# A change to a kernel

A Trainium2 kernel in Tile for eight cores. Each change is traced through the code before it is run; then its result is given, and at the end why.

## The reference

~~~python
import numpy as np
import jax
import jax.numpy as jnp
def _softmax(x, axis=-1):
    return jax.nn.softmax(x, axis=axis)
def _gelu(x):
    return jax.nn.gelu(x, approximate=True)
def _silu(x):
    return jax.nn.silu(x)
def _sigmoid(x):
    return jax.nn.sigmoid(x)
def _layernorm(x, axis=-1, eps=1e-05):
    m = jnp.mean(x, axis=axis, keepdims=True)
    v = jnp.var(x, axis=axis, keepdims=True)
    return (x - m) / jnp.sqrt(v + eps)
def _scatter_add(tgt, idx, src, axis=0):
    return tgt.at[idx].add(src)
def _segment_sum(src, seg, n):
    return jax.ops.segment_sum(src, seg, n)
kernel_name = 'mk_prb_d1_jaxref_r8_150ec5'
def setup_float32(seed: int=0):
    np.random.seed(seed)
    _w = jnp.asarray
    def _L0_attn_setup():
        import jax, jax.numpy as jnp
        import numpy as np
        B, S, D, H = (2, 128, 128, 16)
        DK = D // H
        DE = D // 8
        SCALE = 1.0 / float(np.sqrt(DK))
        def _reference_tuple_inner(X, Wq, Wk, Wv, Wo, We):
            b, s, d = X.shape
            h, dk = (H, d // H)
            ctx = X @ We.T
            influence = jnp.einsum('bqe,bke->bqk', ctx, ctx)
            def heads(W):
                return (X @ W.T).reshape(b, s, h, dk).transpose(0, 2, 1, 3)
            Q, K, V = (heads(Wq), heads(Wk), heads(Wv))
            scores = jnp.einsum('bhqd,bhkd->bhqk', Q, K) * SCALE + 0.1 * influence[:, None]
            attn = jax.nn.softmax(scores, axis=-1)
            out = jnp.einsum('bhqk,bhkd->bhqd', attn, V)
            out = out.transpose(0, 2, 1, 3).reshape(b, s, d) @ Wo.T
            return (out, attn)
        key = jax.random.key(0)
        ks = jax.random.split(key, 6)
        p = lambda k, shape: jax.random.normal(k, shape, dtype=jnp.float32) * 0.02
        return {'X': jax.random.normal(ks[0], (B, S, D), dtype=jnp.float32), 'Wq': p(ks[1], (D, D)), 'Wk': p(ks[2], (D, D)), 'Wv': p(ks[3], (D, D)), 'Wo': p(ks[4], (D, D)), 'We': p(ks[5], (DE, D))}
    _L0_attn_in = _L0_attn_setup()
    def _L0_ffn_setup():
        import jax, jax.numpy as jnp
        import numpy as np
        NUM_EXPERTS = 8
        TOP_K = 2
        key = jax.random.key(0)
        ks = jax.random.split(key, 6)
        B, S, D, F = (2, 256, 128, 512)
        E = NUM_EXPERTS
        sd = 1.0 / np.sqrt(D)
        sf = 1.0 / np.sqrt(F)
        return {'x': jax.random.normal(ks[0], (B, S, D), dtype=jnp.float32), 'gate_w': jax.random.normal(ks[1], (E, D), dtype=jnp.float32) * sd, 'w1': jax.random.uniform(ks[2], (F, E, D), dtype=jnp.float32, minval=-sd, maxval=sd), 'b1': jax.random.uniform(ks[3], (E, F), dtype=jnp.float32, minval=-sd, maxval=sd), 'w2': jax.random.uniform(ks[4], (D, E, F), dtype=jnp.float32, minval=-sf, maxval=sf), 'b2': jax.random.uniform(ks[5], (E, D), dtype=jnp.float32, minval=-sf, maxval=sf)}
    _L0_ffn_in = _L0_ffn_setup()
    _d = {'L0_attn_X': _L0_attn_in['X'], 'L0_attn_Wq': _L0_attn_in['Wq'], 'L0_attn_Wk': _L0_attn_in['Wk'], 'L0_attn_Wv': _L0_attn_in['Wv'], 'L0_attn_Wo': _L0_attn_in['Wo'], 'L0_attn_We': _L0_attn_in['We'], 'L0_ffn_gate_w': _L0_ffn_in['gate_w'], 'L0_ffn_w1': _L0_ffn_in['w1'], 'L0_ffn_b1': _L0_ffn_in['b1'], 'L0_ffn_w2': _L0_ffn_in['w2'], 'L0_ffn_b2': _L0_ffn_in['b2']}
    _x0 = _d['L0_attn_X']
    _d['L0_attn_X'] = jax.random.normal(jax.random.fold_in(jax.random.key(0), 1), (32, 256, 128), dtype=_x0.dtype)
    del _x0
    return _d
def reference_float32(L0_attn_X, L0_attn_Wq, L0_attn_Wk, L0_attn_Wv, L0_attn_Wo, L0_attn_We, L0_ffn_gate_w, L0_ffn_w1, L0_ffn_b1, L0_ffn_w2, L0_ffn_b2):
    def _L0_attn_ref(X, Wq, Wk, Wv, Wo, We):
        import jax, jax.numpy as jnp
        import numpy as np
        B, S, D, H = (2, 128, 128, 16)
        DK = D // H
        DE = D // 8
        SCALE = 1.0 / float(np.sqrt(DK))
        def _reference_tuple_inner(X, Wq, Wk, Wv, Wo, We):
            b, s, d = X.shape
            h, dk = (H, d // H)
            ctx = X @ We.T
            influence = jnp.einsum('bqe,bke->bqk', ctx, ctx)
            def heads(W):
                return (X @ W.T).reshape(b, s, h, dk).transpose(0, 2, 1, 3)
            Q, K, V = (heads(Wq), heads(Wk), heads(Wv))
            scores = jnp.einsum('bhqd,bhkd->bhqk', Q, K) * SCALE + 0.1 * influence[:, None]
            attn = jax.nn.softmax(scores, axis=-1)
            out = jnp.einsum('bhqk,bhkd->bhqd', attn, V)
            out = out.transpose(0, 2, 1, 3).reshape(b, s, d) @ Wo.T
            return (out, attn)
        return _reference_tuple_inner(X, Wq, Wk, Wv, Wo, We)[0]
    def _L0_ffn_ref(x, gate_w, w1, b1, w2, b2):
        import jax, jax.numpy as jnp
        import numpy as np
        NUM_EXPERTS = 8
        TOP_K = 2
        logits = jnp.einsum('bsd,ed->bse', x, gate_w)
        probs = jax.nn.softmax(logits, axis=-1)
        topk_probs, topk_idx = jax.lax.top_k(probs, TOP_K)
        oh = jax.nn.one_hot(topk_idx, NUM_EXPERTS, dtype=x.dtype)
        h = jnp.einsum('bsd,fed,bske->bskf', x, w1, oh)
        h = h + jnp.take(b1, topk_idx, axis=0)
        h = jax.nn.gelu(h)
        y = jnp.einsum('bskf,def,bske->bskd', h, w2, oh)
        y = y + jnp.take(b2, topk_idx, axis=0)
        out = jnp.sum(y * topk_probs[..., None], axis=-2)
        return out
    x = L0_attn_X
    xn = _layernorm(x, axis=-1)
    x = x + _L0_attn_ref(xn, L0_attn_Wq, L0_attn_Wk, L0_attn_Wv, L0_attn_Wo, L0_attn_We) + _L0_ffn_ref(xn, L0_ffn_gate_w, L0_ffn_w1, L0_ffn_b1, L0_ffn_w2, L0_ffn_b2)
    return x
_drawn_inputs = setup_float32
def setup_float32(seed=0):
    import zlib
    import numpy as np
    out = dict(_drawn_inputs(seed))
    spreads = {}
    factors = {'L0_attn_Wq': 8.0,
     'L0_attn_Wk': 8.0,
     'L0_attn_Wv': 8.0,
     'L0_attn_Wo': 8.0,
     'L0_attn_We': 8.0,
     'L0_ffn_b1': 6.983,
     'L0_ffn_b2': 4.924}
    for name, (base, spread) in spreads.items():
        noise = np.random.default_rng([zlib.crc32(name.encode()), seed]).standard_normal(out[name].shape)
        drawn = base * np.exp(spread * noise) if base else spread * noise
        out[name] = jnp.asarray(drawn.astype(out[name].dtype))
    for name, factor in factors.items():
        out[name] = (out[name] * factor).astype(out[name].dtype)
    return out
def setup_inputs():
    return {k: jnp.asarray(v).astype(jnp.bfloat16) for k, v in setup_float32(0).items()}
def reference(**inputs):
    out = reference_float32(**{k: v.astype(jnp.float32) for k, v in inputs.items()})
    return jax.tree.map(lambda v: v.astype(jnp.bfloat16), out)
~~~

## The kernel

This version passes the check below.

~~~python
import concourse.bass as bass
import concourse.tile as tile
from concourse import mybir
from concourse.libnrt import ArmIdentity
from concourse.kernels.custom_comms.operand import get_peer_info
BF = mybir.dt.bfloat16
F32 = mybir.dt.float32
U32 = mybir.dt.uint32
ALU = mybir.AluOpType
ACT = mybir.ActivationFunctionType
AX = mybir.AxisListType
ENG = mybir.EngineType
NB, S, D, H, DK, DE = 4, 256, 128, 16, 8, 16
NT = NB * S // 128
E, F = 8, 512
SCALE = 1.0 / (DK ** 0.5)
HT = NT // 2
CAP = 192
NSC = CAP * E // 128
EW = 2 * F
FAR = 1 << 20
PASSES = 3
ROW = D + 2 + 2 * E
DEN = (1e-25, 1e30)
NG = 16
def input_shard_spec():
    ax = ("core_a", "core_b", "hbm")
    return {"L0_attn_X": (ax, None, None), "L0_ffn_w1": (None, ax, None),
            "L0_ffn_w2": (None, ax, None), "L0_ffn_b1": (ax, None)}
def kernel(tc, ins, outs):
    nc = tc.nc
    out = outs[0]
    X = ins["L0_attn_X"]
    phys = {ArmIdentity(i, n=128).logical: ArmIdentity(i, n=128).pa for i in range(128)}
    with (
        tc.sbuf_pool(name="const", bufs=1) as cp,
        tc.sbuf_pool(name="work", bufs=3) as wp,
        tc.sbuf_pool(name="probs", bufs=6) as pp,
        tc.tile_pool(name="dram", bufs=1, space=bass.MemoryType.DRAM) as dp,
        tc.psum_pool(name="ps_s", bufs=3) as ps_s,
        tc.psum_pool(name="ps_m", bufs=1) as ps_m,
    ):
        wall = cp.tile([128, E, EW], BF, name="wall")
        every = cp.tile([128, 8, NB, 2 * D], BF, name="every")
        av_full = ps_m.tile([128, 512], F32, name="av_full")
        av_bank = av_full[:, 0:2 * H * (DK + 1)].rearrange("p (q h r) -> p q h r", q=2, h=H)
        misc = ps_m.tile([128, 512], F32, name="misc")
        def scratch(dt=F32):
            return misc[:] if dt == F32 else misc[:].bitcast(BF)
        def pair_of_banks():
            t = ps_s.tile([128, 2, 512], F32, name="hd", tag="sp")
            return t[:, 0, :], t[:, 1, :]
        with tc.collective(replica_groups=[list(range(8))], shared_outs=[wall[:], every[:]], sems=3) as cc:
          with tc.manual_schedule(engines={ENG.Activation, ENG.PE}):
            x_sb = cp.tile([128, NT, D], BF, name="x_sb")
            Xv = X[:, :, :].rearrange("b (p t) d -> p b (t d)", t=2)
            xb = x_sb[:].rearrange("p (b t) d -> p b (t d)", t=2)
            wnat = cp.tile([128, 4, D], BF, name="wnat")
            wegn = cp.tile([24, D], BF, name="wegn")
            w1n = cp.tile([128, 4, D], BF, name="w1n")
            w2n = cp.tile([128, F], BF, name="w2n")
            mine = cp.tile([128, EW], BF, name="mine")
            b2n = cp.tile([E, D], BF, name="b2n")
            nc.sync.dma_start(out=xb[:, 0:2, :], in_=Xv[:, 0:2, :])
            nc.scalar.dma_start(out=wnat[:, 1, :], in_=ins["L0_attn_Wk"][:, :])
            nc.sync.dma_start(out=wnat[:, 0, :], in_=ins["L0_attn_Wq"][:, :])
            nc.scalar.dma_start(out=wegn[0:16, :], in_=ins["L0_attn_We"][:, :])
            nc.sync.dma_start(out=xb[:, 2:4, :], in_=Xv[:, 2:4, :])
            nc.sync.dma_start(out=wegn[16:24, :], in_=ins["L0_ffn_gate_w"][:, :])
            nc.sync.dma_start(out=w1n[:], in_=ins["L0_ffn_w1"][:, :, :].rearrange("(c p) e d -> p (c e) d", p=128))
            nc.sync.dma_start(out=w2n[:], in_=ins["L0_ffn_w2"][:, :, :].rearrange("d e f -> d (e f)"))
            nc.sync.dma_start(out=mine[127:128, 0:F], in_=ins["L0_ffn_b1"][:, :])
            nc.sync.dma_start(out=wnat[:, 2, :], in_=ins["L0_attn_Wv"][:, :])
            nc.sync.dma_start(out=wnat[:, 3, :], in_=ins["L0_attn_Wo"][:, :])
            nc.sync.dma_start(out=b2n[:], in_=ins["L0_ffn_b2"][:, :])
            epsb = cp.tile([128, 1], F32, name="epsb")
            nc.vector.memset(epsb[:], 1e-5)
            warm = cp.tile([128, 1], F32, name="warm")
            nc.scalar.activation(out=warm[:], in_=epsb[:], func=ACT.Sqrt)
            aq = cp.tile([128, H, 32], BF, name="aq")
            ak = cp.tile([128, H, 32], BF, name="ak")
            nc.vector.memset(aq[:], 0.0)
            nc.vector.memset(ak[:], 0.0)
            zt = cp.tile([128, NSC * ROW // 2], F32, name="zt")
            nc.vector.memset(zt[:], 0.0)
            Xs = [dp.tile([128 * NSC, ROW // 2], F32, name=f"Xs{h}") for h in range(2)]
            xn = cp.tile([128, NT, ROW], BF, name="xn")
            xnf = xn[:].bitcast(F32)
            for h in range(2):
                nc.sync.dma_start(out=Xs[h][:, :].rearrange("(p s) d -> p (s d)", p=128), in_=zt[:])
            ident = cp.tile([128, 128], BF, name="ident")
            nc.gpsimd.memset(ident[:], 1.0)
            nc.gpsimd.affine_select(out=ident[:], in_=ident[:], pattern=[[-1, 128]], compare_op=ALU.is_equal,
                                    fill=0.0, base=0, channel_multiplier=1)
            ones = cp.tile([128, 128], BF, name="ones")
            nc.gpsimd.memset(ones[:], 1.0)
            iota8 = cp.tile([128, E], F32, name="iota8")
            nc.gpsimd.iota(iota8[:], pattern=[[1, E]], base=0, channel_multiplier=0, allow_small_or_imprecise_dtypes=True)
            su = cp.tile([128, 128], BF, name="su")
            nc.gpsimd.affine_select(out=su[:], in_=ones[:], pattern=[[1, 128]], compare_op=ALU.is_gt,
                                    fill=0.0, base=0, channel_multiplier=-1)
            ce = cp.tile([128, 2, E], F32, name="ce")
            ce4 = ce[:].rearrange("p r (i j) -> p r i j", j=2)
            nc.gpsimd.iota(ce4[:, 0, :, :], pattern=[[3, E // 2], [1, 2]], base=0, channel_multiplier=0, allow_small_or_imprecise_dtypes=True)
            nc.gpsimd.iota(ce4[:, 1, :, :], pattern=[[0, E // 2], [64 * NSC - 1, 2]], base=2 - 128 * NSC, channel_multiplier=0,
                           allow_small_or_imprecise_dtypes=True)
            nc.gpsimd.iota(xnf[:, :, D // 2:D // 2 + 1].rearrange("p (h t) o -> p h (t o)", h=2), pattern=[[0, 2], [128, HT]], base=-256,
                           channel_multiplier=1, allow_small_or_imprecise_dtypes=True)
            tokc = cp.tile([128, HT * 128], BF, name="tokc")
            nc.gpsimd.iota(tokc[:], pattern=[[1, HT * 128]], base=-256, channel_multiplier=0, allow_small_or_imprecise_dtypes=True)
            off = cp.tile([128, 2 * (PASSES - 1), NT], F32, name="off")
            nc.gpsimd.memset(off[:], -4096.0)
            for h in range(2):
                for p in range(PASSES - 1):
                    nc.gpsimd.memset(off[:, h * (PASSES - 1) + p, h * HT:h * HT + HT], float(-CAP * (p + 1)))
            vaug = cp.tile([128, NT, H, DK + 1], BF, name="vaug")
            nc.gpsimd.memset(vaug[:, :, :, DK:DK + 1], 1.0)
            vflat = vaug[:].rearrange("p t h r -> p (t h r)")
            gT = cp.tile([128, E], BF, name="gT")
            wvT = cp.tile([128, D], BF, name="wvT")
            woT = cp.tile([128, D], BF, name="woT")
            hd = [pair_of_banks() for _ in range(3)]
            tw = scratch(BF)
            nc.tensor.transpose(tw[:, 0:128], wnat[:, 1, :], ident[:])
            nc.tensor.transpose(tw[:, 256:280], wegn[:], ident[0:24, 0:24])
            nc.tensor.transpose(tw[:, 128:256], wnat[:, 0, :], ident[:])
            web = tw[:, 256:256 + DE].unsqueeze(1).to_broadcast([128, H, DE])
            st = cp.tile([128, NT, 6], F32, name="st")
            mv = cp.tile([128, NT, 2], F32, name="mv")
            rstd = cp.tile([128, NT], F32, name="rstd")
            xnT = cp.tile([128, NT, 128], BF, name="xnT")
            def emit_st(t0, t1):
                for t in range(t0, t1):
                    nc.vector.bn_stats(out=st[:, t, :], in_=x_sb[:, t, :])
            def emit_ag(t0, t1):
                for t in range(t0, t1):
                    nc.vector.bn_aggr(out=mv[:, t, :], in_=st[:, t, :])
                sl = slice(t0, t1)
                nc.scalar.activation(out=rstd[:, sl], in_=mv[:, sl, 1], func=ACT.Sqrt, bias=epsb[:])
            def emit_norm(t0, t1):
                sl = slice(t0, t1)
                nc.vector.reciprocal(out=rstd[:, sl], in_=rstd[:, sl])
                for t in range(t0, t1):
                    nc.vector.tensor_scalar(out=xn[:, t, 0:D], in0=x_sb[:, t, :], scalar1=mv[:, t, 0:1],
                                            scalar2=rstd[:, t:t + 1], op0=ALU.subtract, op1=ALU.mult)
            def emit_xt(t0, t1, bank):
                tp = bank.bitcast(BF)
                for t in range(t0, t1):
                    nc.tensor.transpose(tp[:, (t - t0) * 128:(t - t0) * 128 + 128], xn[:, t, 0:D], ident[:])
                return lambda: nc.vector.tensor_copy(out=xnT[:, t0:t1, :].rearrange("p t q -> p (t q)"), in_=tp[:, 0:128 * (t1 - t0)])
            qk = cp.tile([128, NG, 2, S], BF, name="qk")
            def emit_qk(n, kbank=None, act=False):
                b, g = divmod(n, 4)
                rhs = xnT[:, 2 * b:2 * b + 2, :].rearrange("p t q -> p (t q)")
                qp = scratch().rearrange("p (i q) -> p i q", i=2)
                kp = qp[:, 0, :] if kbank is None else kbank[:, 0:S]
                for o, w in ((kp, ak), (qp[:, 1, :], aq)):
                    nc.tensor.matmul(o, lhsT=w[:, 4 * g:4 * g + 4, :].rearrange("p h r -> p (h r)"), rhs=rhs, start=True, stop=True)
                if act:
                    return lambda: nc.scalar.copy(out=qk[:, n, :, :], in_=qp)
                if kbank is None:
                    nc.vector.tensor_copy(out=qk[:, n, :, :], in_=qp)
                else:
                    nc.scalar.copy(out=qk[:, n, 0, :], in_=kp)
                    nc.vector.tensor_copy(out=qk[:, n, 1, :], in_=qp[:, 1, :])
            pts = {}
            def emit_s(n):
                sps = [ps_s.tile([128, 2, 2, S], F32, name="sp") for _ in range(2)]
                for kt in range(2):
                    for j in range(4):
                        nc.tensor.matmul(sps[j // 2][:, j % 2, kt, :], lhsT=qk[32 * j:32 * j + 32, n, 0, kt * 128:kt * 128 + 128],
                                         rhs=qk[32 * j:32 * j + 32, n, 1, :], start=True, stop=True)
                for jp in range(2):
                    pt = pp.tile([128, 2, 2, S], BF, name="pt")
                    pts[2 * n + jp] = (pt, sps[jp])
            def emit_exp(u):
                pt, sp = pts[u]
                nc.scalar.activation(out=pt[:], in_=sp[:], func=ACT.Exp, scale=SCALE)
            rc = cp.tile([128, NB, 2, H], F32, name="rc")
            on = cp.tile([128, NB, 2, H, DK], BF, name="on")
            def emit_av(u):
                n, jp = divmod(u, 2)
                b, g = divmod(n, 4)
                pt, _ = pts.pop(u)
                for jj in range(2):
                    h = 4 * g + jp * 2 + jj
                    for qt in range(2):
                        for kt in range(2):
                            nc.tensor.matmul(av_bank[:, qt, h, :], lhsT=pt[:, jj, kt, qt * 128:qt * 128 + 128],
                                             rhs=vaug[:, 2 * b + kt, h, :], start=(kt == 0), stop=(kt == 1))
                if u % 8 == 7:
                    emit_on(b)
            def emit_on(b):
                nc.vector.reciprocal(out=rc[:, b, :, :], in_=av_bank[:, :, :, DK])
                nc.vector.tensor_tensor(out=on[:, b, :, :, :], in0=av_bank[:, :, :, 0:DK],
                                        in1=rc[:, b, :, :].unsqueeze(3).to_broadcast([128, 2, H, DK]), op=ALU.mult)
            ot = cp.tile([128, NB, 2 * 128], BF, name="ot")
            def emit_fin1(b):
                ps = scratch(BF)
                for qt in range(2):
                    nc.tensor.transpose(ps[:, qt * 128:qt * 128 + 128], on[:, b, qt, :, :].rearrange("p h r -> p (h r)"), ident[:])
                nc.vector.tensor_copy(out=ot[:, b, :], in_=ps[:, 0:256])
            fins = [av_full[:].rearrange("p (t d) -> p t d", d=D), misc[:].rearrange("p (t d) -> p t d", d=D)]
            def emit_wo(h):
                for t in range(HT):
                    nc.tensor.matmul(fins[h][:, t, :], lhsT=ot[:, 2 * h + t // 2, (t % 2) * 128:(t % 2) * 128 + 128], rhs=woT[:], start=False, stop=False)
                    nc.tensor.matmul(fins[h][:, t, :], lhsT=gateT[:, h * HT + t, :], rhs=b2n[:], start=False, stop=(h == 0 and t == HT - 1))
            def emit_v(hf):
                vp = scratch().rearrange("p (t h r) -> p t h r", t=4, h=H)
                for i in range(4):
                    nc.tensor.matmul(vp[:, i, :, :], lhsT=xnT[:, 4 * hf + i, :], rhs=wvT[:], start=True, stop=True)
                nc.vector.tensor_copy(out=vaug[:, 4 * hf:4 * hf + 4, :, 0:DK], in_=vp)
            head = tc.manual_schedule(engines={ENG.DVE})
            head.__enter__()
            emit_st(0, 2)
            emit_ag(0, 2)
            emit_st(2, 4)
            emit_norm(0, 2)
            nc.scalar.copy(out=ak[:, :, 0:DK], in_=tw[:, 0:128].rearrange("p (h r) -> p h r", h=H))
            nc.scalar.copy(out=ak[:, :, DK:DK + DE], in_=web)
            nc.scalar.copy(out=aq[:, :, 0:DK], in_=tw[:, 128:256].rearrange("p (h r) -> p h r", h=H))
            nc.scalar.mul(out=aq[:, :, DK:DK + DE], in_=web, mul=0.1 / SCALE)
            nc.scalar.copy(out=gT[:], in_=tw[:, 256 + DE:256 + DE + E])
            ev = emit_xt(0, 2, hd[0][0])
            emit_st(4, 6)
            ev()
            emit_st(6, 8)
            emit_ag(2, 8)
            emit_qk(0, hd[1][0])
            nc.scalar.activation(out=warm[:], in_=epsb[:], func=ACT.Exp)
            emit_s(0)
            emit_norm(2, 8)
            ev = emit_qk(1, act=True)
            emit_xt(2, 4, hd[2][0])()
            emit_xt(4, 8, hd[2][1])()
            emit_exp(0)
            ev()
            emit_exp(1)
            av_flat = av_full
            lg_ps = av_flat[:, 0:NT * E].rearrange("p (t e) -> p t e", e=E)
            for t in range(NT):
                nc.tensor.matmul(lg_ps[:, t, :], lhsT=xnT[:, t, :], rhs=gT[:], start=True, stop=True)
            lg = cp.tile([128, NT, E], F32, name="lg")
            nc.vector.tensor_copy(out=lg[:], in_=lg_ps)
            w1d = cp.tile([128, 4, D], BF, name="w1d")
            nc.gpsimd.tensor_tensor(out=w1d[:], in0=w1n[:], in1=w1n[:, :, D - 1:D].to_broadcast([128, 4, D]), op=ALU.subtract)
            def emit_expert_weights():
                t1 = scratch(BF)
                for c in range(4):
                    nc.tensor.transpose(t1[:, c * 128:c * 128 + 128], w1d[:, c, :], ident[:])
                for c in range(4):
                    nc.tensor.transpose(t1[:, F + c * 128:F + c * 128 + 128], w2n[:, c * 128:c * 128 + 128], ident[:])
                nc.vector.tensor_copy(out=mine[0:127, 0:F], in_=t1[0:127, 0:F])
                nc.vector.tensor_copy(out=mine[:, F:EW], in_=t1[:, F:EW])
                cc.remote_dma_broadcast_einops(wall[:], mine[:], remote_sem=cc.sems[0], repeat="R p f -> S p R f")
                cc.wait_inc(cc.sems[0], 16, acquire=[wall[:]])
            def emit_wvo():
                tv = av_flat[:, 64:192].bitcast(BF)
                nc.tensor.transpose(tv[:, 0:128], wnat[:, 2, :], ident[:])
                nc.tensor.transpose(tv[:, 128:256], wnat[:, 3, :], ident[:])
                def ev():
                    nc.vector.tensor_copy(out=wvT[:], in_=tv[:, 0:128])
                    nc.vector.tensor_copy(out=woT[:], in_=tv[:, 128:256])
                return ev
            emit_s(1)
            ev_wvo = emit_wvo()
            ev = emit_qk(2, act=True)
            emit_exp(2)
            ev()
            mx = cp.tile([128, NT, 8], F32, name="mx")
            mi = cp.tile([128, NT, 8], U32, name="mi")
            for t in range(NT):
                nc.vector.max(out=mx[:, t, :], in_=lg[:, t, :])
            for t in range(NT):
                nc.vector.max_index(out=mi[:, t, :], in_max=mx[:, t, :], in_values=lg[:, t, :])
            ev_wvo()
            mif = cp.tile([128, 2, NT], F32, name="mif")
            nc.vector.tensor_copy(out=mif[:].rearrange("p k t -> p t k"), in_=mi[:, :, 0:2])
            oh = cp.tile([128, 2, NT, E], BF, name="oh")
            nc.vector.tensor_tensor(out=oh[:].rearrange("p k t e -> p (k t) e"),
                                    in0=iota8[:].unsqueeze(1).to_broadcast([128, 2 * NT, E]),
                                    in1=mif[:].rearrange("p k t -> p (k t)").unsqueeze(2).to_broadcast([128, 2 * NT, E]), op=ALU.is_equal)
            ms = cp.tile([128, 2, HT, E], BF, name="ms")
            nc.vector.tensor_tensor(out=ms[:].rearrange("p h t e -> p (h t) e"), in0=oh[:, 0, :, :], in1=oh[:, 1, :, :], op=ALU.add)
            emit_v(0)
            ex = cp.tile([128, NT, E], F32, name="ex")
            nc.vector.tensor_tensor(out=ex[:], in0=mx[:], in1=mx[:, :, 0:1].to_broadcast([128, NT, E]), op=ALU.subtract)
            idx = cp.tile([128, 2, NT], U32, name="idx")
            xs = [cp.tile([128, NSC, ROW // 2], F32, name=f"xs{h}") for h in range(2)]
            rk, q, q1, q2 = (cp.tile([128, NT, E], F32, name=f"rows{i}") for i in range(4))
            qm = cp.tile([128, 2, NT, E], F32, name="qm")
            def emit_rows(r, q, ix):
                bc = [128, NT, E]
                nc.vector.scalar_tensor_tensor(out=q[:], in0=r[:], scalar=float(NSC), in1=ce[:, 0:1, :].to_broadcast(bc), op0=ALU.mult, op1=ALU.add)
                nc.vector.scalar_tensor_tensor(out=q1[:], in0=r[:], scalar=128.0, in1=ce[:, 1:2, :].to_broadcast(bc), op0=ALU.is_ge, op1=ALU.mult)
                nc.vector.tensor_scalar(out=q2[:], in0=r[:], scalar1=float(CAP), scalar2=float(FAR), op0=ALU.is_ge, op1=ALU.mult)
                nc.vector.tensor_tensor(out=q[:], in0=q[:], in1=q1[:], op=ALU.add)
                nc.vector.tensor_tensor(out=q[:], in0=q[:], in1=q2[:], op=ALU.add)
                for k in range(2):
                    nc.vector.tensor_tensor(out=qm[:, k, :, :], in0=oh[:, k, :, :], in1=q[:], op=ALU.mult)
                with nc.allow_low_precision("slot rows are integers, exact in every format used"):
                    nc.vector.tensor_reduce(out=ix[:], in_=qm[:], axis=AX.X, op=ALU.add)
            def emit_scatter(tiles, ix, dst, xt):
                scs = []
                for t in tiles:
                    for k in range(2):
                        i = nc.gpsimd.indirect_dma_start(out=dst[:, :], out_offset=bass.IndirectOffsetOnAxis(ap=ix[:, k, t:t + 1], axis=0),
                                                         in_=xnf[:, t, :], in_offset=None, oob_is_err=False)
                        for p in scs:
                            tc.declare_no_dep(i.ins, p.ins, reason="slots of different assignments are different rows")
                        scs.append(i)
                nc.sync.dma_start(out=xt[:].rearrange("p s d -> p (s d)"), in_=dst[:, :].rearrange("(p s) d -> p (s d)", p=128))
            def emit_route():
                pf = av_flat[:, 0:NT * E].rearrange("p (h t e) -> p h t e", h=2, e=E)
                nc.tensor.matmul(pf, lhsT=su[:], rhs=ms[:], start=True, stop=False)
                for tt in range(HT - 1):
                    n = HT - 1 - tt
                    nc.tensor.matmul(pf[:, :, tt + 1:HT, :], lhsT=ones[:], rhs=ms[:, :, tt:tt + 1, :].to_broadcast([128, 2, n, E]),
                                     start=False, stop=(tt == HT - 2))
                nc.vector.tensor_copy(out=rk[:], in_=pf.rearrange("p h t e -> p (h t) e"))
                emit_rows(rk, q, idx)
                nc.vector.memset(xn[:, :, D - 1:D], 1.0)
            def emit_dispatch():
                for h in range(2):
                    emit_scatter(range(h * HT, h * HT + HT), idx, Xs[h], xs[h])
                nc.gpsimd.tensor_copy(out=xf[:], in_=x_sb[:])
            gateb = cp.tile([128, NT, E], BF, name="gateb")
            gateT = cp.tile([E, NT, 128], BF, name="gateT")
            xf = cp.tile([128, NT, D], F32, name="xf")
            def emit_probs():
                nc.scalar.activation(out=ex[:], in_=ex[:], func=ACT.Exp)
                sm = cp.tile([128, NT], F32, name="sm")
                pr = cp.tile([128, 2, NT], F32, name="pr")
                nc.vector.tensor_reduce(out=sm[:], in_=ex[:], axis=AX.X, op=ALU.add)
                nc.vector.reciprocal(out=sm[:], in_=sm[:])
                nc.vector.tensor_tensor(out=pr[:], in0=ex[:, :, 0:2].rearrange("p t k -> p k t"),
                                        in1=sm[:].unsqueeze(1).to_broadcast([128, 2, NT]), op=ALU.mult)
                gm = cp.tile([128, 2, NT, E], F32, name="gm")
                nc.vector.tensor_tensor(out=gm[:].rearrange("p k t e -> p (k t) e"), in0=oh[:].rearrange("p k t e -> p (k t) e"),
                                        in1=pr[:].rearrange("p k t -> p (k t)").unsqueeze(2).to_broadcast([128, 2 * NT, E]), op=ALU.mult)
                nc.vector.tensor_tensor(out=xnf[:, :, D // 2 + 1:], in0=gm[:, 0, :, :], in1=gm[:, 1, :, :], op=ALU.add)
                nc.vector.tensor_copy(out=gateb[:], in_=xnf[:, :, D // 2 + 1:])
            def emit_gatet():
                gt = scratch(BF)
                for t in range(NT):
                    nc.tensor.transpose(gt[0:E, t * 128:t * 128 + 128], gateb[:, t, :], ident[:])
                nc.vector.tensor_copy(out=gateT[:].rearrange("p t q -> p (t q)"), in_=gt[0:E, :])
            xeT = [cp.tile([128, E, CAP], BF, name=f"xeT{h}") for h in range(2)]
            ys = [cp.tile([128, NSC, D], BF, name=f"ys{h}") for h in range(2)]
            def emit_xet(x, xe, i, bank):
                xp = bank.bitcast(BF).rearrange("p (j q) -> p j q", q=128)
                for j in range(6):
                    nc.tensor.transpose(xp[:, j, :], x[:].bitcast(BF)[:, 6 * i + j, 0:D], ident[:])
                x3 = xp[:, 0:6, :].rearrange("p (i j) q -> p i j q", j=3)
                xev = xe[:, 4 * i:4 * i + 4, :]
                nc.vector.tensor_copy(out=xev[:, :, 0:128].rearrange("p (i j) q -> p i j q", j=2), in_=x3[:, :, 0:2, :])
                nc.vector.tensor_copy(out=xev[:, :, 128:CAP].rearrange("p (i j) q -> p i j q", j=2),
                                      in_=x3[:, :, 2, :].rearrange("p i (j q) -> p i j q", j=2))
            xeT = [cp.tile([128, E, CAP], BF, name=f"xeT{h}") for h in range(2)]
            comb = [cp.tile([128, NSC, HT * 128], BF, name=f"comb{h}") for h in range(2)]
            def emit_comb(x, cm):
                gl = wp.tile([128, E // 2], F32, name="gl", bufs=2)
                for j in range(2):
                    for i in range(E // 2):
                        nc.vector.tensor_copy(out=gl[64 * j:64 * j + 64, i:i + 1], in_=x[64 * j:64 * j + 64, 3 * i + 2, D // 2 + 1 + 2 * i + j:D // 2 + 2 + 2 * i + j])
                for c in range(NSC):
                    i, j = divmod(c, 3)
                    g = gl[:, i:i + 1] if j == 2 else x[:, c, D // 2 + 1 + 2 * i + j:D // 2 + 2 + 2 * i + j]
                    nc.vector.tensor_scalar(out=cm[:, c, :], in0=tokc[:], scalar1=x[:, c, D // 2:D // 2 + 1], scalar2=g, op0=ALU.is_equal, op1=ALU.mult)
            hTs = {}
            def emit_h(xe, e, tag="hT", bufs=5):
                hp = ps_s.tile([128, 4, 256], F32, name="hp", tag="sp")
                for c in range(4):
                    nc.tensor.matmul(hp[:, c, 0:CAP], lhsT=wall[:, e, c * 128:c * 128 + 128], rhs=xe[:, e, :], start=True, stop=True)
                hT = wp.tile([128, 4, CAP], BF, name="hT", tag=tag, bufs=bufs)
                nc.scalar.activation(out=hT[:], in_=hp[:, :, 0:CAP], func=ACT.Gelu_apprx_tanh)
                return hT
            def emit_y(i, hs, y):
                yp = pair_of_banks()[0].rearrange("p (s d) -> p s d", d=D)
                for j in range(2):
                    for c in range(4):
                        nc.tensor.matmul(yp[:, j, :], lhsT=hs[j][:, c, 0:128], rhs=wall[:, 2 * i + j, F + c * 128:F + c * 128 + 128],
                                         start=(c == 0), stop=(c == 3))
                for c in range(4):
                    for j in range(2):
                        nc.tensor.matmul(yp[64 * j:64 * j + 64, 2, :], lhsT=hs[j][:, c, 128:CAP],
                                         rhs=wall[:, 2 * i + j, F + c * 128:F + c * 128 + 128], start=(c == 0), stop=(c == 3))
                nc.vector.tensor_copy(out=y[:, 3 * i:3 * i + 3, :], in_=yp[:, 0:3, :])
            def emit_c(fin, cm, y, i, start=False, stop=False):
                for t in range(HT):
                    for c in range(3 * i, 3 * i + 3):
                        nc.tensor.matmul(fin[:, t, :], lhsT=cm[:, c, t * 128:t * 128 + 128], rhs=y[:, c, :],
                                         start=(start and t == 0 and c == 3 * i), stop=(stop and t == HT - 1 and c == 3 * i + 2))
            early = {4: emit_gatet}
            late = {0: emit_expert_weights, 5: lambda: emit_fin1(0), 6: lambda: emit_v(1), 9: lambda: emit_fin1(1),
                    13: lambda: emit_fin1(2), 14: lambda: [emit_xet(xs[0], xeT[0], i, scratch()) for i in range(2)] + [emit_comb(xs[0], comb[0])],
                    15: lambda: [emit_xet(xs[1], xeT[1], i, scratch()) for i in range(2)] + [emit_comb(xs[1], comb[1])]}
            held = []
            emit_probs()
            emit_route()
            emit_dispatch()
            head.__exit__(None, None, None)
            NOK = NB * 2 * H + 2 * NT
            flag = cp.tile([1, 1], mybir.dt.int32, name="flag")
            def emit_flag():
                ok = cp.tile([128, NOK], F32, name="ok")
                cnt = cp.tile([128, 1], F32, name="cnt")
                cntb = cp.tile([128, 1], BF, name="cntb")
                na = NB * 2 * H
                rcf = rc[:].rearrange("p b t h -> p (b t h)")
                nc.vector.tensor_scalar(out=ok[:, 0:na], in0=rcf, scalar1=1.0 / DEN[1], scalar2=None, op0=ALU.is_ge)
                nc.vector.scalar_tensor_tensor(out=ok[:, 0:na], in0=rcf, scalar=1.0 / DEN[0], in1=ok[:, 0:na], op0=ALU.is_le, op1=ALU.mult)
                nc.vector.tensor_scalar(out=ok[:, na:NOK], in0=idx[:].rearrange("p k t -> p (k t)"), scalar1=float(FAR), scalar2=None, op0=ALU.is_lt)
                nc.vector.tensor_reduce(out=cnt[:], in_=ok[:], axis=AX.X, op=ALU.add)
                nc.vector.tensor_copy(out=cntb[:], in_=cnt[:])
                fp = scratch()
                nc.tensor.matmul(fp[0:1, 0:1], lhsT=cntb[:], rhs=ones[:, 0:1], start=True, stop=True)
                nc.vector.tensor_copy(out=flag[:], in_=fp[0:1, 0:1])
            def emit_guard():
                bad = nc.values_load(flag[0:1, 0:1], min_val=0, max_val=128 * NOK)
                with tc.If(bad < 128 * NOK):
                    emit_general()
            def emit_general():
                ong = cp.tile([128, 2, D], BF, name="ong")
                qkg = cp.tile([128, 2, S], BF, name="qkg")
                vg = cp.tile([128, 2, 4 * (DK + 1)], BF, name="vg")
                with tc.For_i(0, NB) as b:
                    with tc.For_i(0, 4) as g:
                        nc.vector.tensor_copy(out=qkg[:].unsqueeze(1), in_=qk[:, bass.ds(b * 4 + g, 1), :, :])
                        for kt in range(2):
                            nc.vector.tensor_copy(out=vg[:, kt, :], in_=vflat[:, bass.ds(b * (2 * H * (DK + 1)) + g * (4 * (DK + 1)) + kt * H * (DK + 1), 4 * (DK + 1))])
                        for qt in range(2):
                            pg = wp.tile([128, 4, S], BF, name="pg", bufs=2)
                            for jp in range(2):
                                sp = pair_of_banks()
                                top = wp.tile([128, 2], F32, name="top")
                                for jj in range(2):
                                    rows = slice(32 * (2 * jp + jj), 32 * (2 * jp + jj) + 32)
                                    nc.tensor.matmul(sp[jj][:, 0:S], lhsT=qkg[rows, 1, qt * 128:qt * 128 + 128], rhs=qkg[rows, 0, :], start=True, stop=True)
                                    nc.vector.tensor_reduce(out=top[:, jj:jj + 1], in_=sp[jj][:, 0:S], axis=AX.X, op=ALU.max)
                                nc.vector.tensor_scalar(out=top[:], in0=top[:], scalar1=-SCALE, scalar2=None, op0=ALU.mult)
                                for jj in range(2):
                                    nc.scalar.activation(out=pg[:, 2 * jp + jj, :], in_=sp[jj][:, 0:S], func=ACT.Exp, scale=SCALE,
                                                         bias=top[:, jj:jj + 1])
                            tp = pair_of_banks()[0].bitcast(BF).rearrange("p (j k q) -> p j k q", j=4, k=2)
                            for j in range(4):
                                for kt in range(2):
                                    nc.tensor.transpose(tp[:, j, kt, :], pg[:, j, kt * 128:kt * 128 + 128], ident[:])
                            pgt = wp.tile([128, 4, 2, 128], BF, name="pgt", bufs=2)
                            nc.vector.tensor_copy(out=pgt[:], in_=tp)
                            ag = scratch()[:, 0:4 * (DK + 1)].rearrange("p (j r) -> p j r", r=DK + 1)
                            for j in range(4):
                                for kt in range(2):
                                    nc.tensor.matmul(ag[:, j, :], lhsT=pgt[:, j, kt, :], rhs=vg[:, kt, j * (DK + 1):(j + 1) * (DK + 1)],
                                                     start=(kt == 0), stop=(kt == 1))
                            rcg = wp.tile([128, 4], F32, name="rcg")
                            nc.vector.reciprocal(out=rcg[:], in_=ag[:, :, DK])
                            nc.vector.tensor_tensor(out=ong[:, qt, bass.ds(g * 32, 32)].rearrange("p (j r) -> p j r", j=4), in0=ag[:, :, 0:DK],
                                                    in1=rcg[:].unsqueeze(2).to_broadcast([128, 4, DK]), op=ALU.mult)
                    ps = scratch(BF)
                    for qt in range(2):
                        nc.tensor.transpose(ps[:, qt * 128:qt * 128 + 128], ong[:, qt, :], ident[:])
                    nc.vector.tensor_copy(out=ot[:, bass.ds(b, 1), :], in_=ps[:, 0:256].unsqueeze(1))
                rkg = cp.tile([128, NT, E], F32, name="rkg")
                neg = cp.tile([128, NT, E], F32, name="neg")
                ixg = cp.tile([128, 2, NT], U32, name="ixg")
                xg = cp.tile([128, NSC, ROW // 2], F32, name="xg")
                xeg = cp.tile([128, E, CAP], BF, name="xeg")
                yg = cp.tile([128, NSC, D], BF, name="yg")
                cg = cp.tile([128, NSC, HT * 128], BF, name="cg")
                Xg = dp.tile([128 * NSC, ROW // 2], F32, name="Xg")
                with tc.For_i(0, 2) as h:
                    with tc.For_i(0, PASSES - 1) as p:
                        nc.vector.tensor_tensor(out=rkg[:], in0=rk[:], op=ALU.add,
                                                in1=off[:, bass.ds(h * (PASSES - 1) + p, 1), :].rearrange("p o t -> p (o t)").unsqueeze(2).to_broadcast([128, NT, E]))
                        nc.vector.tensor_scalar(out=neg[:], in0=rkg[:], scalar1=0.0, scalar2=8192.0, op0=ALU.is_lt, op1=ALU.mult)
                        nc.vector.tensor_tensor(out=rkg[:], in0=rkg[:], in1=neg[:], op=ALU.add)
                        emit_rows(rkg, q, ixg)
                        nc.sync.dma_start(out=Xg[:, :].rearrange("(p s) d -> p (s d)", p=128), in_=zt[:])
                        emit_scatter(range(NT), ixg, Xg, xg)
                        emit_comb(xg, cg)
                        for i, bank in enumerate(pair_of_banks()):
                            emit_xet(xg, xeg, i, bank)
                        for i in range(E // 2):
                            emit_y(i, [emit_h(xeg, 2 * i + j, "hg", 2) for j in range(2)], yg)
                        fg = scratch().rearrange("p (t d) -> p t d", d=D)
                        for t in range(HT):
                            for c in range(NSC):
                                nc.tensor.matmul(fg[:, t, :], lhsT=cg[:, c, t * 128:t * 128 + 128], rhs=yg[:, c, :], start=(c == 0), stop=(c == NSC - 1))
                        nc.vector.tensor_tensor(out=xf[:, bass.ds(h * HT, HT), :], in0=fg, in1=xf[:, bass.ds(h * HT, HT), :], op=ALU.add)
            ob = cp.tile([128, NB, 2 * D], BF, name="ob")
            ov = out[:, :, :].rearrange("(r b) (p t) d -> p r b (t d)", r=8, t=2)
            def emit_out(h):
                bs = slice(2 * h, 2 * h + 2)
                for b in range(2 * h, 2 * h + 2):
                    nc.vector.tensor_tensor(out=ob[:, b, :].rearrange("p (t d) -> p t d", d=D), in0=fins[h][:, 2 * (b % 2):2 * (b % 2) + 2, :],
                                            in1=xf[:, 2 * b:2 * b + 2, :], op=ALU.add)
                nc.sync.dma_start(out=ov[:, 0, bs, :], in_=ob[:, bs, :])
                for arm in tc.SwitchCoreId([ENG.Pool, ENG.SP], n=128):
                    rank = arm.logical % 8
                    if rank:
                        peer = get_peer_info(arm.pa, phys[arm.logical - rank])
                        cc.remote_dma(every[:, rank, bs, :], ob[:, bs, :], remote_sem=cc.sems[1 + h], pid=peer.peer_pid,
                                      routing_id=peer.peer_routing_id, dma_engine_mask=peer.peer_dma_mask)
                    else:
                        n = 0
                        for r in range(1, 8):
                            n += bin(get_peer_info(phys[arm.logical + r], arm.pa).peer_dma_mask).count("1")
                        cc.wait_inc(cc.sems[1 + h], n, acquire=[every[:, 1:8, bs, :]])
                        for b in range(2 * h, 2 * h + 2):
                            nc.sync.dma_start(out=ov[:, 1:8, b, :], in_=every[:, 1:8, b, :])
            def step(n):
                if n and n + 1 < NG:
                    emit_s(n + 1)
                if n:
                    emit_exp(2 * n + 1)
                if n and n + 1 < NG:
                    emit_exp(2 * n + 2)
                for u in held:
                    emit_av(u)
                held.clear()
                if n in early:
                    early[n]()
                if n:
                    emit_av(2 * n - 1)
                if n + 3 < NG:
                    emit_qk(n + 3)
                if n and n % 4 == 0:
                    held.append(2 * n)
                else:
                    emit_av(2 * n)
                if n in late:
                    late[n]()
            for n in range(NG):
                step(n)
            emit_av(2 * NG - 1)
            emit_fin1(NB - 1)
            def pair_h(k):
                h, i = divmod(k, E // 2)
                for e in (2 * i, 2 * i + 1):
                    hTs[h, e] = emit_h(xeT[h], e)
            def pair_y(k):
                h, i = divmod(k, E // 2)
                emit_y(i, [hTs.pop((h, 2 * i + j)) for j in range(2)], ys[h])
            def pair_c(k):
                h, i = divmod(k, E // 2)
                emit_c(fins[h], comb[h], ys[h], i, start=(i == 0), stop=(k == E - 1))
            ys = [cp.tile([128, NSC, D], BF, name=f"ys{h}") for h in range(2)]
            emit_flag()
            pair_h(0)
            for k in range(3):
                pair_h(k + 1)
                pair_y(k)
                if k:
                    pair_c(k - 1)
          emit_guard()
          with tc.manual_schedule(engines={ENG.Activation, ENG.PE}):
            for k in range(3, E):
                if k < E - 1:
                    pair_h(k + 1)
                pair_y(k)
                pair_c(k - 1)
                if k == E // 2:
                    emit_wo(0)
                    emit_out(0)
                if k == E - 2:
                    emit_wo(1)
            pair_c(E - 1)
          emit_out(1)
~~~

## The check

Each version is built for the chip and then run in the instruction-level simulator with its race detector on. The run must end, and the outputs must be finite and agree with the reference within bounds. A version can fail by a data race, a semaphore race, a deadlock, NaN or inf, wrong values, a read of memory that it has not written, or a refusal by the build. The simulator fills memory that was never written with NaN and refuses most reads of bytes that still belong to an earlier tile. Tile gives a tile its slot at its first write; tiles of one tag take their slots in the order in which the code first writes them, while other ready work may be reordered; a deadlock over slots is found when the kernel is built.

## Change 1, to the kernel above

~~~diff
--- before.py
+++ after.py
@@ -293,7 +293,7 @@
                 bc = [128, NT, E]
                 nc.vector.scalar_tensor_tensor(out=q[:], in0=r[:], scalar=float(NSC), in1=ce[:, 0:1, :].to_broadcast(bc), op0=ALU.mult, op1=ALU.add)
                 nc.vector.scalar_tensor_tensor(out=q1[:], in0=r[:], scalar=128.0, in1=ce[:, 1:2, :].to_broadcast(bc), op0=ALU.is_ge, op1=ALU.mult)
-                nc.vector.tensor_scalar(out=q2[:], in0=r[:], scalar1=float(CAP), scalar2=float(FAR), op0=ALU.is_ge, op1=ALU.mult)
+                nc.vector.tensor_scalar(out=q2[:], in0=r[:], scalar1=100.0, scalar2=float(FAR), op0=ALU.is_ge, op1=ALU.mult)
                 nc.vector.tensor_tensor(out=q[:], in0=q[:], in1=q1[:], op=ALU.add)
                 nc.vector.tensor_tensor(out=q[:], in0=q[:], in1=q2[:], op=ALU.add)
                 for k in range(2):
~~~

### Trace

1. The diff has one hunk, in `emit_rows`. The overflow test that fills `q2` compares `r` with `100.0` instead of `float(CAP)`, which is 192. It touches the SBUF tiles `r`, `q2`, `q`, `qm` and the index tile `ix`. There are two callers: `emit_rows(rk, q, idx)` in `emit_route`, and `emit_rows(rkg, q, ixg)` in `emit_general`. Shapes, PSUM banks, tags and semaphores stay as they were.

2. Legality: the scalar remains an fp32 immediate of a VectorE `tensor_scalar` on SBUF fp32, with the same ops. No byte count changes. This closes at once.

3. Which assignments reach rank 100? One half has HT = 4 tiles of 128 tokens, so 512 tokens and 1024 assignments over E = 8 experts: a mean of 128 per expert. `rk` comes from `su` (a strict prefix within a tile) plus `ones` over the earlier tiles, so it is each assignment's rank within its half and expert. By pigeonhole some expert has at least 128 assignments. At most 8*100 = 800 of the 1024 keep a rank below 100, so at least 224 per half are at 100 or above, whatever the routing.

4. Index by hand, expert 0:
   - Rank 0 gives q = 0.
   - Rank 99 gives 1188, with q2 = 0, a valid row of the 128*12 = 1536.
   - Rank 100 gives 1200 + 1048576, far outside.
   - Rank 130 gives 1560 + (2 - 1536) + 1048576 = 1048602, also outside.
   
   All these are integers below 2^24, so fp32 holds them exactly. The scatter has `oob_is_err=False`, so those rows are not written and no error is raised.

5. Are the unwritten rows a read of unwritten memory? Each `Xs[h]` is first filled from `zt`, which is memset to 0. A skipped slot therefore reads as zeros: token tag 0 and gate 0. In `emit_comb` the `is_equal` against `tokc` can match the token whose tag is 0, but it is multiplied by gate 0. The result is finite and contributes nothing. That suspicion closes.

6. Does the guard see the loss? `emit_flag` tests `idx` with `scalar1=float(FAR)` and `is_lt`. The lost indices are at least FAR, so their terms are 0. NOK = 4*2*16 + 16 = 144, exact in bf16, and the full count is 18432. At least 448 terms fail over both halves, so `tc.If(bad < 128 * NOK)` is taken and `emit_general` runs.

7. Does `emit_general` recover them? `off` holds `-CAP * (p + 1)` for p = 0, 1: -192 and -384.
   - Rank 100 at p = 0: -92, `neg` = 8192, so 8100, at least 100, hence FAR.
   - Rank 100 at p = 1: -284 becomes 7908, again FAR.
   - Rank 191 at p = 0: -1 becomes 8191, FAR.
   - Rank 192 at p = 0: 0, accepted.
   
   Hence ranks 100 to 191 are sent neither by the first dispatch nor by any pass. Ranks 292 to 383, should they occur, are lost too. The pass stride remains 192 while the accepted window is 100.

8. Does the branch itself break something earlier? Before the guard, `pair_c(0)` and `pair_c(1)` accumulate in `fins[0]`, which is `av_full`. The branch uses `scratch()`, which is `misc`, and tiles of tag `sp`. `fins[1]` shares `misc`, but its first accumulation is `pair_c(4)`, after the branch. The Trainium skill's PSUM page confines a first matmul's clearing to its own 2 KiB bank, so the open sums in `av_full` survive. `ot` is rewritten before `emit_wo(0)` reads it, and `xf` is written in `emit_dispatch` before the branch adds to it. No fault shows here.

9. Do the scatters still hit different rows, as `declare_no_dep` claims? Kept ranks map to the same distinct rows as before, and dropped ones write nothing. The claim holds.

10. Size of the error: a lost assignment loses its gated `gelu(...) @ w2` term. Its `b2` part survives through `gateT`. With w2 uniform within 1/sqrt(512) over F = 512, the expert output is about 0.2, times a gate of roughly 0.3. So the typical error is several hundredths per element, with larger peaks, on at least 224 assignments per half. The output is of order 1. The numerical bounds are not printed, so this leaves a little room.

11. Weighing: no ordering or memory fault appears, and the values remain finite. On every schedule, over a fifth of the expert contributions vanish and the fallback skips exactly that window. The forecast is wrong values, the only doubt being a loose bound.

Verdict before the run: it gives wrong values (chance of passing: 7 in 100).

### Result

The version gave wrong values.

~~~text
AssertionError: relative error 2.464477e-02 > 2e-2
assert 0.024644772020541307 < 0.02
~~~

## Trying a fix

Step 7 found this fault: the relative error 2.464477e-02 above 2e-2 fits ranks 100 to 191, skipped by `off`. The repair needs a stride of 100 and, since one expert's rank in a half can reach 511, `PASSES = 6`; the test against 100 stays.

~~~diff
--- before.py
+++ after.py
@@ -20,5 +20,5 @@
 EW = 2 * F
 FAR = 1 << 20
-PASSES = 3
+PASSES = 6
 ROW = D + 2 + 2 * E
 DEN = (1e-25, 1e30)
@@ -113,5 +113,5 @@
             for h in range(2):
                 for p in range(PASSES - 1):
-                    nc.gpsimd.memset(off[:, h * (PASSES - 1) + p, h * HT:h * HT + HT], float(-CAP * (p + 1)))
+                    nc.gpsimd.memset(off[:, h * (PASSES - 1) + p, h * HT:h * HT + HT], -100.0 * (p + 1))
             vaug = cp.tile([128, NT, H, DK + 1], BF, name="vaug")
             nc.gpsimd.memset(vaug[:, :, :, DK:DK + 1], 1.0)
~~~

The first dispatch takes ranks 0 to 99 and five passes take 100 to 599 in adjoining windows, so each assignment is added once. Negative ranks still become at least 7692, and the other half's at least 4096, so both are refused. `off` grows from 128 to 320 bytes per partition, a small amount. The remaining risk is a fault in the fallback hidden by the value error, though its body has already run to the end. Chance of passing: 91 in 100.

The patched version passed the check.

The run confirms the repair as a pair: a stride of 100 and six windows, with the test at 100 kept. It was not run on a chip. The patch cures the fault. Neither hunk ran alone, so the run does not show that five fallback passes were needed for this routing. It gives up the two-pass fallback: ten loop bodies run over both halves instead of four. The other place to mend is the `q2` test, restored to `float(CAP)`.

## Why change 1 failed

The deciding rule comes from the code: the window that one pass accepts must equal the step between passes, and the windows together must reach past the largest rank. Before the change both were `CAP`, and three windows covered 576 ranks, more than the 512 possible. A chip would be harmed too: the loss is index arithmetic in the program, not a checker's objection.

The trace in hindsight. Step 7 decided it, with step 3 proving that ranks of at least 100 always occur. Steps 10 and 11 claim too much: they treat the 224 assignments per half that the first dispatch drops as lost "on every schedule". By step 7's own arithmetic the passes recover ranks 192 to 291 and 384 to 483, so a skewed routing loses fewer: one expert with 324 assignments and seven with 100 lose 124. The 224 is a floor only where no expert exceeds 192 per half, and the routing is not printed. Step 7's list of further lost ranks, 292 to 383, is incomplete: 484 to 511 would be lost as well, should they occur. Step 4 rested on the unprinted handling of out-of-range rows under `oob_is_err=False`. Step 10 was an estimate against unprinted bounds; the result settles that doubt, and the error passed the limit only narrowly. The patched version's pass bears out step 7: the test at 100 does no harm once the passes step by it and reach every rank.

To carry over. When a change lowers an overflow threshold in a helper that the first dispatch and its fallback share, check that the fallback's offsets step by the same threshold and that its passes still reach the largest rank, and trace one rank between the old and new values through every pass.
